# A change to a kernel

A Trainium2 kernel in raw Bass. Each change is traced through the code before it is run; then its result is given, and at the end why.

## The inputs

From the reference program:

~~~python
kernel_name = 'mk_seq_postln_d1_jaxref_r8_6734e9'
~~~

The reference program's inputs, by name, type and shape:

~~~text
L0_attn_x: float32 [8, 256, 128]
L0_attn_Wq: float32 [128, 128]
L0_attn_bq: float32 [128]
L0_attn_Wk: float32 [128, 8]
L0_attn_bk: float32 [8]
L0_attn_Wv: float32 [128, 8]
L0_attn_bv: float32 [8]
L0_attn_Wo: float32 [128, 128]
L0_attn_bo: float32 [128]
L0_ffn_g1: float32 [128]
L0_ffn_g2: float32 [128]
L0_ffn_wq: float32 [128, 1024]
L0_ffn_wk: float32 [128, 256]
L0_ffn_wv: float32 [128, 256]
L0_ffn_wo: float32 [1024, 128]
L0_ffn_router_w: float32 [128, 8]
L0_ffn_router_b: float32 [8]
L0_ffn_w1: float32 [8, 128, 256]
L0_ffn_w2: float32 [8, 128, 256]
L0_ffn_w3: float32 [8, 256, 128]
~~~

## The kernel

This version passes the check below. Parts that the changes do not touch are left out, as marked.

~~~python
from contextlib import ExitStack
import numpy as np
import concourse.bass as bass
from concourse import mybir
F32 = mybir.dt.float32
F32R = mybir.dt.float32r
BF16 = mybir.dt.bfloat16
ALU = mybir.AluOpType
ACT = mybir.ActivationFunctionType
AX = mybir.AxisListType
P = 128
NB, T, C = 8, 256, 128
NT = T // P
NTILES = NB * NT
H = 16
DA = C // H
DB = 64
HKV = 4
G = H // HKV
E, HID = 8, 256
CAP = NB * T // E
EPS_LN, EPS_RMS = 1e-5, 1e-6
NEG = -1e30
PASSES = [(0, NTILES - 2 * NT), (NTILES - 2 * NT, NTILES)]
PARTS = PASSES
COUNT = [hi - lo + E - 1 for lo, hi in PASSES]
START = [0, COUNT[0]]
ROWS = P * 4 * E
assert P * sum(COUNT) < ROWS
GROUPS = [(i, list(range(START[i] + k, START[i] + min(k + 2, COUNT[i])))) for i in range(2) for k in range(0, COUNT[i], 2)]
NG = len(GROUPS)
NG0 = (COUNT[0] + 1) // 2
CHUNKS_X = [[(START[i] + k, START[i] + min(k + 4, COUNT[i])) for k in range(0, COUNT[i], 4)] for i in range(2)]
GATHERS = [(0, 6), (6, 12), (12, 16)]
FINAL = PASSES
QA = DA * (H + 1)
QB = (H + HKV) * DB
DIAG0, OFF, DIAG1 = 0, 1, 2
BLOCKS = {DIAG0: (0, 0), OFF: (0, 1), DIAG1: (1, 1)}
CHUNKS = [(DIAG0, 0), (DIAG0, 1), (OFF, 0), (DIAG1, 0), (OFF, 1), (DIAG1, 1)]
KINDS_A = [DIAG0, OFF, DIAG1]
CHUNKS_A = [(kind, half) for kind in KINDS_A for half in range(2)]
NCH = len(CHUNKS)
ORDER = [("TA", "tv0"), ("TA", "tv1"), ("MA", "am0"), ("MA", "am1"), ("MB", "bm0"), ("MB", "bm1"),
         ("TA", "ot0"), ("TA", "ot1"), ("SB", "bv0"), ("MA", "am2"), ("MA", "am3"), ("TA", "ao0"), ("TA", "ao1"),
         ("MB", "bm2"), ("MB", "bm3"), ("SB", "bv1"), ("SB", "sm0"), ("MA", "am4"), ("MA", "am5"),
         ("MB", "bm4"), ("MB", "bm5"), ("SB", "bv2"), ("MA", "am6"), ("MA", "am7"), ("MA", "nm0"), ("PB", "bx"),
         ("TB", "bo0"), ("TB", "bo1"), ("MA", "am8"), ("MA", "am9"), ("MB", "bm6"), ("MB", "bm7"),
         ("PB", "p00"), ("PB", "p01"), ("PB", "p02"), ("SB", "bv3"), ("SB", "sm1"),
         ("MA", "am10"), ("MA", "am11"), ("MA", "nm1"), ("MB", "bm8"), ("MB", "bm9"),
         ("PB", "p10"), ("PB", "p11"), ("PB", "p12"), ("PA", "ax"), ("MB", "bm10"), ("MB", "bm11"), ("MB", "nmT"),
         ("PA", "qkv"), ("TB", "xfT"), ("SA", "av0"), ("PB", "r00"), ("PB", "r01"), ("PB", "r02"), ("TB", "lg"),
         ("PB", "r10"), ("PB", "r11"), ("PB", "r12"), ("SA", "av1"),
         ("PA", "qT0"), ("PA", "qT1"), ("PA", "kT0"), ("PA", "kT1")]
AHEAD = {"PA": 4, "MA": 3, "SA": 3, "TA": 2, "PB": 2, "MB": 1, "SB": 0, "TB": -1}
FIRST = -AHEAD["PA"]
AT_LAST = {"bv0": ["bv0", "cnt0"], "sm0": ["ws00", "ws01", "rk0"], "bv3": [], "sm1": ["ws10", "ws11", "bv3"]}
BETWEEN = {(0, 1): ["bo0", "bo1"], (2, 1): ["xfT"], (3, 0): ["lg"], (4, 0): ["cnt1"], (5, 0): ["rk1"]}
def stages(step):
    return {x for x, a in AHEAD.items() if 0 <= step + a < NB}
class Ring:
    def __init__(self, banks):
        self.banks, self.at = banks, {}
        for step in range(FIRST, NB):
            for stage, name in ORDER:
                if stage in stages(step):
                    for n in AT_LAST.get(name, [name]) if step == NB - 1 else [name]:
                        self.add(step, n)
        self.add(NB, "xg0")
        for n in range(NG + 1):
            for name in BETWEEN.get((n, 0), []) + [f"ht{n - 1}"] * (n > 0) + [f"xg{n + 1}"] * (n + 1 < NG) \
                    + [f"dn{n - 2}"] * (n > 1) + BETWEEN.get((n, 1), []):
                self.add(NB, name)
        self.add(NB, f"dn{NG - 1}")
    def add(self, step, name):
        self.at[step, name] = len(self.at)
    def bank(self, step, name):
        return self.at[step, name] % self.banks
    def full(self, step, name):
        return self.at[step, name] + 1
    def freed(self, step, name):
        return self.at[step, name] // self.banks
RING = Ring(4)
def consts():
    pos = np.arange(T, dtype=np.float32).reshape(NT, P)
    def freq(d, n):
        return (np.float32(1.0) / np.float32(10000.0) ** (np.arange(0, d, 2, dtype=np.float32) / np.float32(d)))
    fa = freq(DA, DA // 2)
    ang = pos[:, :, None] * fa[None, None, :]
    ca = np.concatenate([np.cos(ang), -np.cos(ang)], -1)
    sa = np.concatenate([np.sin(ang), np.sin(ang)], -1)
    fb = (np.float32(10000.0) ** (-np.arange(0, DB, 2, dtype=np.float32) / np.float32(DB))).astype(np.float32)
    ang = (pos[:, :, None] * fb[None, None, :]).astype(np.float32)
    cb = np.concatenate([np.cos(ang), np.cos(ang)], -1)
    sb = np.concatenate([-np.sin(ang), np.sin(ang)], -1)
    rot = np.concatenate([x.transpose(1, 0, 2).reshape(P, -1) for x in (ca, sa, cb, sb)], 1)
    p = np.arange(P)
    tri = (p[:, None] <= p[None, :]).astype(np.float32)
    iota = np.tile(np.arange(E, dtype=np.float32), (P, 1))
    spare = ROWS + np.arange(NTILES)[None, :] * P + np.arange(P)[:, None] + 1
    full_tiles = np.tile(P * np.arange(4, dtype=np.float32), (P, 1))
    before = np.tile(np.tri(E, k=-1, dtype=np.float32).reshape(1, -1), (P, 1))
    places = np.tile(np.arange(sum(COUNT), dtype=np.float32), (P, 1))
    f = np.concatenate([np.eye(P), rot, iota + 1, E - iota, np.ones((P, P)), spare, full_tiles, before, places], 1) \
# ... lines 105 to 116 left out
CF_FULL = CF_SPARE + NTILES
CF_BEFORE, CF_PLACES = CF_FULL + 4, CF_FULL + 4 + E * E
# ... lines 119 to 133 left out
def build(nc, x, Wq, bq, Wk, bk, Wv, bv, Wo, bo, g1, g2, wq, wk, wv, wo, router_w, router_b,
          w1, w2, w3, cf, cb, out):
    with ExitStack() as ctx:
# ... lines 137 to 146 left out
        def sem(name):
            return ctx.enter_context(nc.semaphore(name))
# ... lines 149 to 159 left out
        spare = cft[:, CF_SPARE:CF_SPARE + NTILES]
        full_tiles = cft[:, CF_FULL:CF_FULL + 4]
        before = cft[:, CF_BEFORE:CF_BEFORE + E * E].rearrange("p (e f) -> p e f", e=E)
# ... lines 163 to 178 left out
        x_all = sb("x_all", [P, NTILES, C])
        x1_all = sb("x1_all", [P, NTILES, C])
# ... lines 181 to 185 left out
        lg_all = sb("lg_all", [P, NTILES, E])
# ... lines 187 to 209 left out
        rda = sb("rda", [P, NT, H])
        va = [sb(f"va{u}", [P, NT, RG]) for u in range(2)]
        vb = [sb(f"vb{u}", [P, NT, HKV, DB]) for u in range(2)]
        pvb = [sb(f"pvb{u}", [P, HKV // 2, NT, 512]) for u in range(2)]
        smb = sb("smb", [P, NT, 512])
        flat2 = sb("flat2", [P, E * HID])
        flat0, flat1 = (b[:, :, :, :].rearrange("p a b c -> p (a b c)") for b in pvb)
        qz = flat2[:, 0:NT * H * RG].rearrange("p (t h r) -> p t h r", t=NT, h=H)
        oa_tok = flat2[:, NT * H * RG:NT * H * RG + NT * C].rearrange("p (t h d) -> p t h d", t=NT, h=H)
        prod_a = flat2[:, NT * (H * RG + C):NT * (H * RG + C + 2 * QA)].rearrange("p (i t k) -> p i t k", i=2, t=NT)
        w12_flat = pt[:, 2:4].rearrange("p a h t -> p (a h t)")
        w12 = w12_flat.rearrange("p (e w n) -> p e w n", e=E, w=2)
        w3_flat = flat0[:, 0:E * HID // P * C]
        w3s = flat0[:, 0:E * HID // P * C].rearrange("p (e k c) -> p e k c", e=E, k=HID // P)
        zeros = flat1[:, 0:4 * C]
        flat_q = qkr[:, :, :].rearrange("p t n -> p (t n)")
        xe = [flat_q[:, 0:COUNT[0] * C].rearrange("p (t c) -> p t c", c=C),
              flat1[:, 0:COUNT[1] * C].rearrange("p (t c) -> p t c", c=C)]
        ysb = flat_q[:, COUNT[0] * C:COUNT[0] * C + 4 * C].rearrange("p (a t c) -> p a t c", a=2, c=C)
        xgT = [xT_a, xT_b]
        flat_p = [pt[:, i].rearrange("p h t -> p (h t)") for i in range(2)]
        yg = [flat_p[i][:, 0:(hi - lo) * C].rearrange("p (t c) -> p t c", c=C) for i, (lo, hi) in enumerate(PASSES)]
        gated, hid = (flat2[:, 1024 * i:1024 * (i + 1)].rearrange("p (a t n) -> p a t n", a=2, t=2) for i in range(2))
        hidT = pvs[:, :, :].rearrange("p a (t k c) -> p a t k c", t=2, k=HK)
        asb = prod[:, :, :].rearrange("p a (t n) -> p a t n", t=2)
        sums = sb("sums", [2 * H, P])
        oT = sb("oT", [P, HKV // 2, NT, G, P])
        y = sb("y", [P, NT, C])
        stat = sb("stat", [P, NT, 6])
        mv = sb("mv", [P, NT, 2])
        junk = sb("junk", [P, NT, C])
        xn = sb("xn", [P, NT, C])
        xf = sb("xf", [P, NT, C])
        xfT = sb("xfT", [P, T])
        class Root:
            def __init__(self, name):
                self.ss, self.v, self.ln, self.r0, self.a, self.r = (
                    sb(f"{name}_{x}", [P, NT]) for x in ("ss", "v", "ln", "r0", "a", "r"))
        root_a, root_p, root_t = Root("root_a"), Root("root_p"), Root("root_t")
        top = sb("top", [P, 2, NTILES])
        late = kz[:, :, :].rearrange("p t n -> p (t n)")
        oh, rt = (late[:, 2 * NTILES * E * i:2 * NTILES * E * (i + 1)].rearrange("p (k t e) -> p k t e", k=2, t=NTILES)
                  for i in range(2))
        rv = late[:, 4 * NTILES * E:5 * NTILES * E].rearrange("p (t e) -> p t e", t=NTILES)
        fstat = late[:, 5 * NTILES * E:5 * NTILES * E + 6 * NTILES].rearrange("p (t x) -> p t x", t=NTILES)
        oh_b = sb("oh_b", [P, 2, NTILES, E], BF16)
        ru = sb("ru", [P, 4, NTILES])
        slot = sb("slot", [P, 2, NTILES])
        sidx = sb("sidx", [P, NTILES], mybir.dt.uint32)
        gidx = sb("gidx", [P, NTILES], mybir.dt.uint32)
        tmap = sb("tmap", [P, sum(COUNT)], mybir.dt.int32)
        chosen = sb("chosen", [P, NTILES, E], BF16)
        over = late[:, 832:832 + 4 * E].rearrange("p (e j) -> p e j", e=E)
        pref = late[:, 864:864 + E * E].rearrange("p (e f) -> p e f", e=E)
        ended = late[:, 928:928 + COUNT[0] * E]
        held, first, last = (late[:, 1096 + E * i:1096 + E * (i + 1)] for i in range(3))
        ahead = late[:, 1120:1120 + COUNT[0]]
        fits, score = (late[:, at:at + 2 * NTILES].rearrange("p (k t) -> p k t", k=2) for at in (736, 1220))
        inv_t = sb("inv_t", [P, 512 // RG])
        wy, wx = (late[:, at:at + NTILES] for at in (768, 784))
        fmv = late[:, 1140:1140 + 2 * NTILES].rearrange("p (t k) -> p t k", k=2)
        froot = late[:, 1172:1172 + 3 * NTILES].rearrange("p (k t) -> p k t", k=3)
        carrier = sb("carrier", [P, 1])
        map_in, share_in, keep_in = sem("map_in"), sem("share_in"), sem("keep_in")
        ch_in = sem("ch_in")
        oh_in, e_in, chain_r = sem("oh_in"), sem("e_in"), sem("chain_r")
        up_full = sem("up_full")
# ... lines 277 to 286 stand in the diff
        wb_in = sem("wb_in")
        w12_in, w3_in = sem("w12_in"), sem("w3_in")
        wo_in = sem("wo_in")
        x0_in, x_in = sem("x0_in"), sem("x_in")
        prep = sem("prep")
        zeroed = sem("zeroed")
        full = sem("full")
        free = [sem(f"free{b}") for b in range(RING.banks)]
        sc_a, sc_b = sem("sc_a"), sem("sc_b")
        probs_a, probs_b = sem("probs_a"), sem("probs_b")
        xn_in = sem("xn_in")
        prod_in = sem("prod_in")
        rot_in = sem("rot_in")
        add_in = sem("add_in")
        v_in = sem("v_in")
        hi_in = sem("hi_in")
        kz_in = sem("kz_in")
        chain_k = sem("chain_k")
        chain_o = sem("chain_o")
        r_dma = [sem("r_dma0"), sem("r_dma1")]
        n_dma = sem("n_dma")
        s_dma = sem("s_dma")
        i_dma = sem("i_dma")
        b_dma = sem("b_dma")
        inv_in = sem("inv_in")
        oT_in = sem("oT_in")
        chain_a, chain_p, chain_t = sem("chain_a"), sem("chain_p"), sem("chain_t")
        var_a, var_p, var_t = sem("var_a"), sem("var_p"), sem("var_t")
        ln_a, ln_p, ln_t = sem("ln_a"), sem("ln_p"), sem("ln_t")
        r0_a, r0_p, r0_t = sem("r0_a"), sem("r0_p"), sem("r0_t")
        x1_in = sem("x1_in")
        z_in = sem("z_in")
        xf_in = sem("xf_in")
        xfa_in = sem("xfa_in")
        out_dma = sem("out_dma")
        def pt_b(kind):
            return pt[:, kind % 2]
        def pt_a(kind):
            return pt[:, 2 + kind % 2]
        def counted(part):
            lo, hi = PARTS[part]
            return ps_r[:, RING.bank(NB - (part == 0), f"cnt{part}"), 0:2 * (hi - lo) * E] \
                .rearrange("p (k t e) -> p k t e", k=2, t=hi - lo)
        def ranked(i):
            lo, hi = PASSES[i]
            return ps_r[:, RING.bank(NB - 1 + i, f"rk{i}"), 0:(hi - lo + 1) * E].rearrange("p (t e) -> p t e", e=E)
        def emptied(eng, s, name):
            eng.wait_ge(free[RING.bank(s, name)], RING.freed(s, name) + 1)
        def filled(eng, s, name):
            eng.wait_ge(full, RING.full(s, name))
            return RING.bank(s, name)
        block = ctx.enter_context(nc.Block())
        @block.sync
        def _(sp):
            nc.sync.dma_start(cft[:, 0:CF_FIRST], cf[:, 0:CF_FIRST]).then_inc(w_in, 16)
            nc.sync.dma_start(wa[:, 0:C], Wq).then_inc(w_in, 16)
            nc.sync.dma_start(wa[:, C:C + DA], Wk).then_inc(w_in, 16)
            nc.sync.dma_start(wa[:, C + DA:], Wv).then_inc(w_in, 16)
            sp.wait_ge(prep, 1)
            lo = 0
            for b in (bq, bk, bv, bo, router_b):
                hi = lo + b.shape[0]
                nc.sync.dma_start(bias[0:2 * RG + 1:RG, lo:hi], b[None, :].broadcast_to([3, hi - lo])).then_inc(w_in, 16)
                lo = hi
            nc.sync.dma_start(cbt[:, :], cb).then_inc(c_in, 16)
            nc.sync.dma_start(cft[:, CF_FIRST:], cf[:, CF_FIRST:]).then_inc(c_in, 16)
            nc.sync.dma_start(woa[:, :], Wo).then_inc(wo_in, 16)
            sp.wait_ge(wb_in, WB_IN)
            sp.wait_ge(zx_in, 1)
            nc.sync.dma_start(xs_dram[0:ROWS, :].rearrange("(e p j) c -> p e (j c)", e=E, p=P),
                              zeros.unsqueeze(1).broadcast_to([P, E, 4 * C])).then_inc(z_dma, 16)
            for i in range(2):
                nc.sync.dma_start(ys_dram[i][P * COUNT[i]:, :], zeros[0:1, 0:C]).then_inc(z_dma, 16)
            def divisors(s):
                sp.wait_ge(inv_sb, s)
                nc.sync.dma_start(inv_dram, sums[:, :]).then_inc(i_dma, 16)
                sp.wait_ge(i_dma, 16 * s)
                for b in range(2):
                    nc.sync.dma_start(oT[DB * b:DB * (b + 1)].rearrange("p k t g c -> p (k t g c)"),
                                      inv_dram[H * b:H * (b + 1), :].rearrange("(o h) c -> o (h c)", o=1)
                                      .broadcast_to([DB, H * P])) \
                        .then_inc(b_dma, 16)
            def row_of_max_a(s, t):
                emptied(sp, s, f"nm{t}")
                rows = qta[NROW::RG, :, P * t:P * (t + 1)]
                nc.sync.dma_start(rows.bitcast(F32), nega[t][:, :].bitcast(F32)).then_inc(r_dma[t], 16)
            for s in range(FIRST, NB):
                on = stages(s)
                if s + AHEAD["TA"] == NB:
                    sp.wait_ge(x1_in, NB)
                    for i, w in enumerate((w1, w2)):
                        nc.sync.dma_start(w12[:, :, i, :], w.rearrange("e c h -> c e h")).then_inc(w12_in, 16)
                if "TB" in on:
                    divisors(s)
                if "MA" in on:
                    row_of_max_a(s, 0)
                if "SB" in on and s < NB - 1:
                    emptied(sp, s, "sm1")
                    for b in range(2):
                        nc.sync.dma_start(sums[H * b:H * (b + 1), :], smb[RG * b::DB].rearrange("p t c -> p (t c)")) \
                            .then_inc(s_dma, 16)
                if "MA" in on:
                    row_of_max_a(s, 1)
                if "MB" in on:
                    emptied(sp, s, "nmT")
                    for t in range(NT):
                        nc.sync.dma_start(nrow[0:1, :, P * t:P * (t + 1)],
# ... lines 394 to 400 stand in the diff
                emptied(sp, NB, f"dn{n}")
                nc.sync.dma_start(rows(ys_dram[i], g[0] - START[i], g[-1] + 1 - START[i]), ysb[:, n % 2, 0:len(g), :]) \
                    .then_inc(ys_dma[n % 2], 16)
            for i, (lo, hi) in enumerate(FINAL):
                sp.wait_ge(fin_in, i + 1)
                nc.sync.dma_start(out.rearrange("b (t p) c -> p (b t) c", p=P)[:, lo:hi, :],
                                  z_all[:, lo:hi, :]).then_inc(out_dma, 16)
            sp.wait_ge(out_dma, 16 * len(FINAL))
        @block.gpsimd
        def _(pool):
            nc.gpsimd.memset(bias[:, :], 0.0).then_inc(prep, 1)
            nc.gpsimd.memset(ones3[:, :], 0.0).then_inc(zeroed, 1)
            nc.gpsimd.memset(oT[:, 0, 0, 0, 0:1], 0.0).then_inc(oT_in, 1)
            nc.gpsimd.memset(kz[:, :, :], 0.0).then_inc(zeroed, 1)
            for u in range(2):
                nc.gpsimd.memset(va[u][:, :, :], 0.0).then_inc(zeroed, 1)
            nc.gpsimd.memset(qz[:, :, :, :], 0.0)
            pool.wait_ge(zeroed, 4)
            nc.gpsimd.memset(kz[:, :, :].rearrange("p t (a r) -> p t a r", a=4)[:, :, :, NROW], 1.0)
            for u in range(2):
                ins = nc.gpsimd.memset(va[u][:, :, DA:DA + 1], 1.0)
            ins.then_inc(prep, 1)
            pool.wait_ge(c_in, C_IN)
            nc.gpsimd.tensor_copy(nrow[:, :, :].rearrange("p h (t c) -> p (h t) c", t=NT),
                                  kmask.unsqueeze(1).broadcast_to([P, H * NT, P])).then_inc(prep, 1)
            def spread_a(n):
                pool.wait_ge(chain_k, n + 1)
                both = qkr_a[:, :, 0:QA].rearrange("p t (h d) -> p t h d", d=DA)
                high = hr[:, :, :].bitcast(F32).rearrange("p t (h d) -> p t h d", d=DA)
                nc.gpsimd.tensor_tensor(qz[:, :, :, 2 * DA:3 * DA], both[:, :, 0:H, :], high[:, :, 0:H, :],
                                        ALU.subtract)
                for i in range(2):
                    nc.gpsimd.tensor_copy(qz[:, :, :, DA * i:DA * (i + 1)], high[:, :, 0:H, :])
                places = kz[:, :, :].rearrange("p t (a r) -> p t a r", a=4)
                one, hi_k = (x[:, :, H:, :].broadcast_to([P, NT, 4, DA]) for x in (both, high))
                for i in (0, 2):
                    nc.gpsimd.tensor_copy(places[:, :, :, DA * i:DA * (i + 1)], hi_k)
                nc.gpsimd.tensor_tensor(places[:, :, :, DA:2 * DA], one, hi_k, ALU.subtract).then_inc(kz_in, 1)
            def add_rotary(s, t):
                for i in range(3):
                    emptied(pool, s, f"p{t}{i}")
                    w = 512 if i < 2 else HKV * DB
                    part = qkr[:, t, 512 * i:512 * i + w]
                    nc.gpsimd.tensor_tensor(part, part, prod[:, (3 * t + i) % 2, 0:w], ALU.add).then_inc(add_in, 1)
            def scatter(i, lo, hi, src):
# ... lines 446 to 461 stand in the diff
                    pool.wait_ge(b_dma, 32 * s)
                    for k in range(HKV // 2):
                        ins = nc.gpsimd.tensor_tensor(
                            oT[:, k], pvb[1 - u][:, k, :, :].rearrange("p t (g c) -> p t g c", g=G), oT[:, k], ALU.mult)
                    ins.then_inc(oT_in, 1)
                if "PB" in on:
                    add_rotary(s, 0)
                    add_rotary(s, 1)
                if "PA" in on:
                    spread_a(s + AHEAD["PA"])
                if s == FIRST:
                    for z in range(2):
                        nc.gpsimd.memset(kdiag[z][:, :, :, :].bitcast(F32), 0.0).then_inc(zeroed, 1)
                    nc.gpsimd.memset(zeros, 0.0).then_inc(zx_in, 1)
                if "PB" in on:
                    pool.wait_ge(add_in, 6 * (s + 2) + 6)
                    if "SB" in on:
                        pool.wait_ge(full, RING.full(s, "sm1"))
                    nc.gpsimd.tensor_copy(vb[u][:, :, :, :].rearrange("p t k d -> p t (k d)"), qkr[:, :, QB:]) \
                        .then_inc(v_in, 1)
                if s == NB - 1:
                    pool.wait_ge(xfa_in, NB - 2)
                    scatter(0, *PASSES[0], xf_all)
                if "TB" in on:
# ... lines 486 to 499 stand in the diff
            pool.wait_ge(share_in, 2)
            keep_inputs(NTILES - 2 * NT, NTILES - NT, xf_all[:, NTILES - 2 * NT:, :])
            keep_inputs(NTILES - NT, NTILES, xf)
            for a in range(2):
                pool.wait_ge(ys_dma[a], 16 * ((NG0 + 1 - a) // 2))
            for k in range(*PASSES[0]):
                gather(k, 0, k // 6)
            for a in range(2):
                pool.wait_ge(ys_dma[a], 16 * ((NG + 1 - a) // 2))
            for k in range(*PASSES[1]):
                gather(k, 1, 2)
        @block.tensor
        def _(pe):
            order = iter(RING.at)
            def fill(s, name):
                assert next(order) == (s, name)
                b, f = RING.bank(s, name), RING.freed(s, name)
                if f > 0:
                    pe.wait_ge(free[b], f)
                return ps_r[:, b, :]
            def mask_rows(s, name, i):
                o = fill(s, name)
                heads = 4 if i < 4 else 2
                o = o.rearrange("p (h k) -> p h k", h=heads)
                nc.tensor.matmul(o[:, :, P * (i >= 4):], ident_b, qmask.unsqueeze(1).broadcast_to([P, heads, P]),
                                 start=True, stop=False, skip_group_check=True)
                return o
            def turn_x(s, name, x):
                o = fill(s, name)
                for t in range(NT):
                    mm = nc.tensor.transpose(o[:, P * t:P * (t + 1)], x[:, t, :], ident)
                mm.then_inc(full, 1)
            pe.wait_ge(prep, 2)
            pe.wait_ge(w_in, W_IN)
            pe.wait_ge(bias_in, BIAS_OPS)
            def project_out_a(s):
                for t in range(NT):
                    o = fill(s, f"ao{t}")
                    if t == 0:
                        emptied(pe, s, "ot0")
                        emptied(pe, s, "ot1")
                    nc.tensor.matmul(o[:, 0:C], oTa[:, P * t:P * (t + 1)], woa[:, :], start=True, stop=False)
                    nc.tensor.matmul(o[:, 0:C], ones3[:, :], bo3, start=False, stop=True).then_inc(full, 1)
            def scores_a(s, c):
                n = s + AHEAD["SA"]
                kind = KINDS_A[c]
                kt, qt = BLOCKS[kind]
                if n or c:
                    pe.wait_ge(probs_a, E_A * n + 2 * c)
                if c == 0 and s >= 0:
                    pe.wait_ge(probs_b, E_B * (s + 1))
                pe.wait_ge(r_dma[qt], 16 * (n + 1))
                o = [ps_st[:, a // 2, a % 2, :].rearrange("p (h t) -> p h t", h=4) for a in range(4)]
                for a in range(4) if kind != OFF else ():
                    nc.tensor.matmul(o[a], ident_b, kmask.unsqueeze(1).broadcast_to([P, 4, P]), start=True, stop=False)
                for a in range(4):
                    rows = slice(RG * a, RG * a + NROW + 1)
                    mm = nc.tensor.matmul(o[a], kta[rows, a, P * kt:P * (kt + 1)], qta[rows, :, P * qt:P * (qt + 1)],
                                          start=kind == OFF, stop=True, tile_position=(RG * a, 0))
                    if a % 2:
                        mm.then_inc(sc_a, 1)
            def values_a(s, qt):
                n = s + AHEAD["SA"]
                o = fill(s, f"av{qt}")
                if qt == 0:
                    emptied(pe, s - 1, "qkv")
# ... lines 566 to 652 left out
            def counts(part):
                lo, hi = PARTS[part]
                pe.wait_ge(oh_in, part + 1)
                fill(NB - (part == 0), f"cnt{part}")
                o = counted(part)
# ... lines 658 to 664 left out
            def ranks(i):
                lo, hi = PASSES[i]
# ... lines 667 to 882 left out
            def up(n, i, g):
# ... lines 884 to 886 left out
                for t, tile in enumerate(g):
                    mm = nc.tensor.matmul(ps_st[:, n % 2, t, :], xgT[n % 2][:, P * t:P * (t + 1)],
                                          w12_flat[:, bass.ds(expert[tile] * 2, 2 * HID)], start=True, stop=True)
# ... lines 890 to 897 left out
            def down(n, g):
                emptied(pe, NB, f"ht{n}")
                o = fill(NB, f"dn{n}")
                for t, tile in enumerate(g):
                    at = expert.pop(tile)
                    for k in range(HK):
                        mm = nc.tensor.matmul(o[:, C * t:C * (t + 1)], hidT[:, n % 2, t, k, :],
                                              w3_flat[:, bass.ds(at + C * k, C)], start=k == 0, stop=k == HK - 1)
# ... lines 906 to 939 left out
        def _(dve):
# ... lines 941 to 949 left out
            def mean_square(src, root, chain, at, var):
                for t in range(NT):
                    nc.vector.tensor_tensor_reduce(junk[:, t, :], src[:, t, :], src[:, t, :], 1.0, 0.0, ALU.mult,
# ... lines 953 to 984 left out
            def rotate_a(s):
# ... lines 986 to 993 left out
                src = ps_r[:, b, 0:NT * (QA + DA)].rearrange("p (t k) -> p t k", t=NT)
                m1, m2 = prod_a[:, 0], prod_a[:, 1]
                half = DA // 2
                nc.vector.tensor_tensor(heads(m1, 0, DA), heads(src, 0, DA), tab(0, 0, DA), ALU.mult)
                nc.vector.tensor_tensor(heads(m2, 0, half), heads(src, half, DA), tab(1, 0, half), ALU.mult)
                nc.vector.tensor_tensor(heads(m2, half, DA), heads(src, 0, half), tab(1, half, DA), ALU.mult) \
                    .then_inc(prod_in, 1)
                nc.vector.tensor_copy(va[n % 2][:, :, 0:DA], src[:, :, QA:]).then_inc(free[b], 1)
# ... lines 1002 to 1043 left out
            def rotate(s, t):
                n = s + AHEAD["PB"]
                for i in range(3):
# ... lines 1047 to 1058 left out
                    src, m2 = ps_r[:, b, 0:w], prod[:, (3 * t + i) % 2, 0:w]
                    if i == 2:
                        nc.vector.tensor_copy(qkr[:, t, QB:], ps_r[:, b, w:])
                    nc.vector.tensor_tensor(heads(qkr[:, t, 512 * i:512 * i + w], 0, DB), heads(src, 0, DB),
                                            tab(0, 0, DB), ALU.mult)
                    nc.vector.tensor_tensor(heads(m2, 0, half), heads(src, half, DB), tab(1, 0, half), ALU.mult)
                    nc.vector.tensor_tensor(heads(m2, half, DB), heads(src, 0, half), tab(1, half, DB),
                                            ALU.mult).then_inc(free[b], 1)
            def split(s, t):
                u, n = s % 2, s + AHEAD["PB"]
                for i in range(3):
# ... lines 1070 to 1072 left out
                    src = ps_r[:, b, :].rearrange("p (j t) -> p j t", j=4)
                    if i < 2:
                        ins = nc.vector.tensor_tensor(qlo[u][:, 4 * i:4 * i + 4, cols], src,
                                                      qhi[u][:, 4 * i:4 * i + 4, cols].bitcast(F32), ALU.subtract)
                    else:
                        for k in range(2):
                            half = slice(DB * k, DB * (k + 1))
                            ins = nc.vector.tensor_tensor(klo[u][half, :, cols], src[half, 0:2],
# ... lines 1081 to 1085 left out
            def step(s):
# ... lines 1087 to 1096 left out
                if s == NB - 1:
# ... lines 1098 to 1101 left out
                    shares(*PASSES[0], 1)
# ... lines 1103 to 1191 left out
            def first_choices(part):
                lo, hi = PARTS[part]
                n = hi - lo
                here = slice(lo, hi)
                emptied(dve, NB - 2 + 2 * part, "lg")
                src = lg_all[:, here, :]
                for k in range(2):
                    link(V.tensor_reduce(top[:, k, here], src, AX.X, ALU.max))
                    link(TT(rt[:, 0, here], src, top[:, k, here].unsqueeze(2).broadcast_to([P, n, E]), ALU.is_equal))
# ... lines 1201 to 1204 left out
                    if k == 0:
                        link(V.scalar_tensor_tensor(rt[:, 1, here], oh[:, 0, here], -3e38, lg_all[:, here, :],
                                                    ALU.mult, ALU.add))
                        src = rt[:, 1, here]
                link(V.tensor_copy(oh_b[:, :, here, :], oh[:, :, here, :]))
                TT(ru[:, 1, here], top[:, 1, here], top[:, 0, here], ALU.subtract).then_inc(oh_in, 1)
            def admit(part):
                lo, hi = PARTS[part]
                n = hi - lo
                here = slice(lo, hi)
                s = NB - (part == 0)
                b = filled(dve, s, f"cnt{part}")
                V.tensor_copy(rt[:, :, here], counted(part)).then_inc(free[b], 1)
                emptied(dve, s, f"cnt{part}")
# ... lines 1219 to 1238 left out
            def slots(i):
                lo, hi = PASSES[i]
                n, count = hi - lo, COUNT[i]
                here = slice(lo, hi)
                dve.wait_ge(ch_in, i + 1)
                b = filled(dve, NB - 1 + i, f"rk{i}")
                total = ranked(i)[:, n, :]
                link(TT(over[:, :, :], total.unsqueeze(2).broadcast_to([P, E, 4]),
                        full_tiles.unsqueeze(1).broadcast_to([P, E, 4]), ALU.is_gt))
                link(V.tensor_reduce(held, over[:, :, :], AX.X, ALU.add))
                link(TT(pref[:, :, :], held.unsqueeze(1).broadcast_to([P, E, E]), before, ALU.mult))
                link(V.tensor_reduce(first, pref[:, :, :], AX.X, ALU.add))
                link(V.tensor_scalar(last, first, float(P), float(P * START[i]), ALU.mult, ALU.add))
                TT(rt[:, 0, here], ranked(i)[:, 0:n, :], last.unsqueeze(1).broadcast_to([P, n, E]), ALU.add) \
                    .then_inc(free[b], 1)
                emptied(dve, NB - 1 + i, f"rk{i}")
                link(TT(rt[:, 0, here], rt[:, 0, here], chosen[:, here], ALU.mult))
                link(V.tensor_reduce(slot[:, 0, here], rt[:, 0, here], AX.X, ALU.max))
                link(V.scalar_tensor_tensor(slot[:, 1, here], slot[:, 0, here], 0.0, spare[:, here], ALU.is_equal, ALU.mult))
                V.scalar_tensor_tensor(sidx[:, here], slot[:, 0, here], -1.0, slot[:, 1, here], ALU.add, ALU.add) \
                    .then_inc(sc_in, 1)
                link(TT(last, first, held, ALU.add))
                e3 = ended[:, 0:count * E].rearrange("p (t e) -> p t e", e=E)
                link(TT(e3, places[:, 0:count].unsqueeze(2).broadcast_to([P, count, E]),
                        last.unsqueeze(1).broadcast_to([P, count, E]), ALU.is_ge))
                link(V.tensor_reduce(ahead[:, 0:count], e3, AX.X, ALU.add))
                V.tensor_scalar(tmap[:, START[i]:START[i] + count], ahead[:, 0:count], float(E - 1), float(HID),
                                ALU.min, ALU.mult).then_inc(map_in, 1)
                dve.wait_ge(sc_in, i + 1)
                link(V.tensor_scalar(slot[:, 1, here], slot[:, 0, here], 0.0, float(P * sum(COUNT[:i + 1]) + 1),
                                     ALU.is_equal, ALU.mult))
                link(V.scalar_tensor_tensor(gidx[:, here], slot[:, 0, here], float(-1 - P * START[i]), slot[:, 1, here], ALU.add, ALU.add))
            for s in range(FIRST, NB):
                step(s)
            def newton_root(v, a, r):
                I32 = mybir.dt.int32
                link(V.tensor_scalar(a.bitcast(I32), v.bitcast(I32), 1, None, ALU.logical_shift_right))
                link(V.tensor_scalar(r.bitcast(I32), a.bitcast(I32), -1, 0x5f3759df, ALU.mult, ALU.add))
                link(V.tensor_scalar(v, v, -0.5, None, ALU.mult))
                for _ in range(3):
                    link(TT(a, r, r, ALU.mult))
                    link(TT(a, a, v, ALU.mult))
                    link(V.scalar_tensor_tensor(r, a, 1.5, r, ALU.add, ALU.mult))
            def gate(n, g):
                dve.wait_ge(a_in, n + 1)
                if n > 1:
                    dve.wait_ge(hid_in, n - 1)
                t = len(g)
                TT(gated[:, n % 2, 0:t, :], asb[:, n % 2, 0:t, :], ps_st[:, n % 2, 0:t, HID:], ALU.mult) \
                    .then_inc(prod_e, 1)
            def take_hidden(n, g):
                b = filled(dve, NB, f"ht{n}")
                w = len(g) * HID
                V.tensor_copy(hidT[:, n % 2].rearrange("p t k c -> p (t k c)")[:, 0:w], ps_r[:, b, 0:w]) \
                    .then_inc(free[b], 1)
            def take_outputs(n, g):
                b = filled(dve, NB, f"dn{n}")
                if n > 1:
                    dve.wait_ge(ys_dma[n % 2], 16 * (n // 2))
                V.tensor_copy(ysb[:, n % 2, 0:len(g), :], ps_r[:, b, 0:len(g) * C].rearrange("p (t c) -> p t c", c=C)) \
                    .then_inc(free[b], 1)
            def add_kept(lo, hi, count):
                dve.wait_ge(keep_in, count)
                for k in range(lo, hi):
                    kept = xf[:, k - (NTILES - NT), :] if k >= NTILES - NT else xf_all[:, k, :]
                    ins = TT(z_all[:, k, :], z_all[:, k, :], kept, ALU.add)
                link(ins)
# ... lines 1306 to 1312 stand in the diff
                link(ins)
            def layernorm(f):
                lo, hi = FINAL[f]
                for i in range(lo, hi):
                    ins = V.bn_stats(fstat[:, i, :], z_all[:, i, :])
                link(ins)
                for i in range(lo, hi):
                    ins = V.bn_aggr(fmv[:, i, :], fstat[:, i, :])
                link(ins)
                fv, fa, fr = (froot[:, x, lo:hi] for x in range(3))
                link(V.tensor_scalar(fv, fmv[:, lo:hi, 1], EPS_LN, None, ALU.add))
                newton_root(fv, fa, fr)
                for i in range(lo, hi):
                    ins = V.tensor_scalar(z_all[:, i, :], z_all[:, i, :], fmv[:, i, 0:1], froot[:, 2, i:i + 1],
                                          ALU.subtract, ALU.mult)
                ins.then_inc(fin_in, 1)
            def between(n, half):
                if (n, half) == (0, 1):
                    residual(NB, NB - 1)
                    mean_square(y, root_t, chain_t, CHAIN_B * (NB - 1), var_t)
                if (n, half) == (1, 0):
                    dve.wait_ge(var_t, NB)
                    newton_root(root_t.v[:, :], root_t.a[:, :], root_t.r[:, :])
                    dve.wait_ge(xfa_in, NB - 1)
                    for t in range(NT):
                        ins = V.scalar_tensor_tensor(xf[:, t, :], y[:, t, :], root_t.r[:, t:t + 1], g2b[:, :],
                                                     ALU.mult, ALU.mult)
                    ins.then_inc(xf_in, 1)
                if (n, half) == (3, 0):
                    take_logits(NB, NB - 1)
                    first_choices(1)
                if (n, half) == (4, 0):
                    admit(1)
                if (n, half) == (5, 0):
                    slots(1)
                if (n, half) == (8, 1):
                    shares(*PASSES[1], 2)
                if (n, half) == (12, 1):
                    dve.wait_ge(z_in, NB)
                    add_kept(0, 6, 1)
                if (n, half) == (13, 1):
                    add_kept(6, 12, 1)
                if (n, half) == (14, 1):
                    add_kept(12, 16, 3)
                if (n, half) == (15, 1):
                    add_outputs(0)
            divide_values(NB - 1, 1)
            for n, (i, g) in enumerate(GROUPS):
                gate(n, g)
                between(n, 0)
                if n > 0:
                    take_hidden(n - 1, GROUPS[n - 1][1])
                if n > 1:
                    take_outputs(n - 2, GROUPS[n - 2][1])
                between(n, 1)
            take_hidden(NG - 1, GROUPS[NG - 1][1])
            take_outputs(NG - 2, GROUPS[NG - 2][1])
            take_outputs(NG - 1, GROUPS[NG - 1][1])
            add_outputs(1)
            layernorm(0)
            add_outputs(2)
            layernorm(1)
        @block.scalar
        def _(act):
            nc.scalar.dma_start(x_all[:, 0:NT, :], x[0].rearrange("(t p) c -> p t c", p=P)).then_inc(x0_in, 16)
            nc.scalar.preload_act_table_set("natural_log_exp_and_others")
# ... lines 1379 to 1445 left out
            def high_parts(s, t):
                u = s % 2
                for i in range(3):
                    b = filled(act, s, f"r{t}{i}")
                    src = ps_r[:, b, :].rearrange("p (j t) -> p j t", j=4)
                    cols = slice(P * t, P * (t + 1))
                    if i < 2:
                        ins = nc.scalar.activation(qhi[u][:, 4 * i:4 * i + 4, cols], src, ACT.Copy)
                    else:
                        for k in range(2):
                            half = slice(DB * k, DB * (k + 1))
                            ins = nc.scalar.activation(kdiag[u][half, :, k, cols], src[half, 0:2], ACT.Copy)
# ... lines 1458 to 1461 left out
            def step(s):
# ... lines 1463 to 1465 left out
                if s == 0:
                    act.wait_ge(z_dma, 48)
                exp(s, 0)
                exp(s, 1)
                if s == NB - 1:
                    weigh(*PASSES[0], 1)
# ... lines 1472 to 1541 left out
            for n, (i, g) in enumerate(GROUPS):
# ... lines 1543 to 1548 left out
                if n == 7:
                    nc.scalar.preload_act_table_set("natural_log_exp_and_others")
                    weigh(*PASSES[1], 2)
# ... lines 1552 to 1569 left out
~~~

## The check

Each version is built for the chip and then run in the instruction-level simulator with its race detector on. The run must end, and the outputs must be finite and agree with the reference within bounds. A version can fail by a data race, a semaphore race, a deadlock, NaN or inf, wrong values, a read of memory that it has not written, or a refusal by the build. The simulator fills memory that was never written with NaN and refuses most reads of bytes that still belong to an earlier tile.

## Change 1, to the kernel above

~~~diff
--- before.py
+++ after.py
@@ -277,10 +277,11 @@
         a_in = sem("a_in")
         prod_e = sem("prod_e")
         hid_in = sem("hid_in")
-        zx_in, z_dma, sc_in, sc_dma = sem("zx_in"), sem("z_dma"), sem("sc_in"), sem("sc_dma")
+        zx_in, z_dma, sc_in = sem("zx_in"), sem("z_dma"), sem("sc_in")
+        sc_dma = [sem("sc_dma0"), sem("sc_dma1")]
         xe_in = [[sem(f"xe_in{i}{k}") for k in range(len(CHUNKS_X[i]))] for i in range(2)]
         ys_dma = [sem("ys_dma0"), sem("ys_dma1")]
-        yg_in = [sem(f"yg_in{i}") for i in range(len(GATHERS))]
+        yg_in = [[sem(f"yg_in{i}{a}") for a in range(2)] for i in range(len(GATHERS))]
         chain_f, fin_in = sem("chain_f"), sem("fin_in")
         inv_sb = sem("inv_sb")
         w_in, c_in, bias_in = sem("w_in"), sem("c_in"), sem("bias_in")
@@ -394,7 +395,8 @@
                                           negmax[H * t:H * (t + 1), :]).then_inc(n_dma, 16)
             sp.wait_ge(oT_in, 1 + NB - 1)
             nc.sync.dma_start(w3s, w3.rearrange("e (k p) c -> p e k c", p=P)).then_inc(w3_in, 16)
-            sp.wait_ge(sc_dma, 16 * (PASSES[0][1] - PASSES[0][0]))
+            for a in range(2):
+                sp.wait_ge(sc_dma[a], 8 * (PASSES[0][1] - PASSES[0][0]))
             for k, (lo, hi) in enumerate(CHUNKS_X[0]):
                 nc.sync.dma_start(xe[0][:, lo:hi, :], rows(xs_dram, lo, hi)).then_inc(xe_in[0][k], 16)
             for n, (i, g) in enumerate(GROUPS):
@@ -446,16 +448,24 @@
                 pool.wait_ge(sc_in, i + 1)
                 pool.wait_ge(z_dma, 48)
                 for k in range(lo, hi):
+                    if k > 1:
+                        pool.wait_ge(sc_dma[k % 2], 16 * (k // 2))
                     nc.gpsimd.indirect_dma_start(xs_dram[:, :], bass.IndirectOffsetOnAxis(sidx[:, k:k + 1], 0),
-                                                 src[:, k - lo, :], None).then_inc(sc_dma, 16)
+                                                 src[:, k - lo, :], None).then_inc(sc_dma[k % 2], 16)
             def keep_inputs(lo, hi, src):
                 for k in range(lo, hi):
                     ins = nc.gpsimd.tensor_tensor(src[:, k - lo, :], src[:, k - lo, :],
                                                   wx[:, k:k + 1].broadcast_to([P, C]), ALU.mult)
                 ins.then_inc(keep_in, 1)
             def gather(k, i, f):
+                lo, hi = GATHERS[f]
+                if k > lo + 1:
+                    pool.wait_ge(yg_in[f][k % 2], 16 * ((k - lo) // 2))
+                elif lo > PASSES[i][0]:
+                    before = GATHERS[f - 1][1] - GATHERS[f - 1][0]
+                    pool.wait_ge(yg_in[f - 1][k % 2], 16 * (before // 2))
                 nc.gpsimd.indirect_dma_start(yg[i][:, k - PASSES[i][0], :], None, ys_dram[i][:, :],
-                                             bass.IndirectOffsetOnAxis(gidx[:, k:k + 1], 0)).then_inc(yg_in[f], 16)
+                                             bass.IndirectOffsetOnAxis(gidx[:, k:k + 1], 0)).then_inc(yg_in[f][k % 2], 16)
             for s in range(FIRST, NB):
                 on, u, m = stages(s), s % 2, s - 1
                 if "TB" in on:
@@ -486,14 +496,16 @@
                     pool.wait_ge(xf_in, m + 1)
                     nc.gpsimd.tensor_copy(xf_all[:, NT * m:NT * (m + 1), :], xf[:, :, :]).then_inc(xfa_in, 1)
             lo, hi = PASSES[0]
-            pool.wait_ge(sc_dma, 16 * (hi - lo))
+            for a in range(2):
+                pool.wait_ge(sc_dma[a], 8 * (hi - lo))
             pool.wait_ge(share_in, 1)
             keep_inputs(lo, hi, xf_all)
             pool.wait_ge(xfa_in, NB - 1)
             pool.wait_ge(xf_in, NB)
             scatter(1, NTILES - 2 * NT, NTILES - NT, xf_all[:, NTILES - 2 * NT:, :])
             scatter(1, NTILES - NT, NTILES, xf)
-            pool.wait_ge(sc_dma, 16 * NTILES)
+            for a in range(2):
+                pool.wait_ge(sc_dma[a], 8 * NTILES)
             for k, (lo, hi) in enumerate(CHUNKS_X[1]):
                 nc.gpsimd.dma_start(xe[1][:, lo - START[1]:hi - START[1], :], rows(xs_dram, lo, hi)) \
                     .then_inc(xe_in[1][k], 16)
@@ -1306,7 +1318,8 @@
             def add_outputs(part):
                 lo, hi = GATHERS[part]
                 i = part // 2
-                dve.wait_ge(yg_in[part], 16 * (hi - lo))
+                for a in range(2):
+                    dve.wait_ge(yg_in[part][a], 8 * (hi - lo))
                 for k in range(lo, hi):
                     ins = V.scalar_tensor_tensor(z_all[:, k, :], yg[i][:, k - PASSES[i][0], :], wy[:, k:k + 1],
                                                  z_all[:, k, :], ALU.mult, ALU.add)
~~~

### Trace

1. The hunks, in order.
 - Declarations: `sc_dma` becomes a list `sc_dma0`, `sc_dma1`; each of the three `yg_in` entries becomes a pair.
 - SP: the single wait before the `xe[0]` loads becomes two waits at `8 * (PASSES[0][1] - PASSES[0][0])`.
 - `scatter`: for `k > 1` a wait on `sc_dma[k % 2]` at `16 * (k // 2)`, and the increment goes to `sc_dma[k % 2]`.
 - `gather`: local `lo, hi`, waits on `yg_in[f][k % 2]` or on the previous group's pair, and the increment goes to `yg_in[f][k % 2]`.
 - Pool tail: two waits at `8 * (hi - lo)` and two at `8 * NTILES`.
 - DVE `add_outputs`: two waits at `8 * (hi - lo)`.
 - No buffer, bank, shape or index changes.

2. Constants. NB = 8 and NT = 2 give NTILES = 16 and `PASSES = [(0, 12), (12, 16)]`. `COUNT` is 12 + 7 = 19 and 4 + 7 = 11. Groups: 10 for the first pass and 6 for the second, so NG0 = 10 and NG = 16. `GATHERS` is (0,6), (6,12), (12,16). All lower bounds are even.

3. Declarations. Does every use of the old scalar follow the renaming? The printed uses are SP's wait, `scatter`, two Pool tail waits, `gather` and `add_outputs`; each is in the diff. No other printed line names `sc_dma` or `yg_in`. The names `sc_dma0` and `yg_in00` collide with none of the printed ones. Four semaphores are added; the printed list has under a hundred of the 256 on the core, of which some are reserved. Closed on the printed lines.

4. `scatter`, first trips. k = 0 issues on `sc_dma[0]` and k = 1 on `sc_dma[1]` with no new wait. k = 2 waits `sc_dma[0] >= 16`, which only scatter 0 can supply, since scatter 2 is not yet issued. k = 3 waits `sc_dma[1] >= 16`, supplied by scatter 1 alone. Middle: k = 7 waits `sc_dma[1] >= 48`, from scatters 1, 3 and 5. End of pass 0: k = 11 waits `sc_dma[1] >= 80`, from 1, 3, 5, 7 and 9.

5. Pass 1 uses the absolute k although `src` is indexed by `k - lo`. k = 12 waits `sc_dma[0] >= 96`, exactly the six even scatters of pass 0. k = 13 waits `sc_dma[1] >= 96`. k = 14, in the separate call with `xf`, waits `sc_dma[0] >= 112`: seven even ones, 0 to 12. k = 15 waits 112 on the other. Totals end at 128 each. At no time are two transfers in flight on one semaphore. The Trainium skill's DMA page warns that two DMAs sharing a semaphore can meet a threshold with partial counts; here each threshold names one set of increments.

6. The aggregate waits. SP wants 8 * 12 = 96 on both, which is six complete transfers each. Could a pass-1 scatter fill either count early? Scatter 12 is issued only after Pool has itself seen 96 on `sc_dma[0]`, and the Pool tail saw 96 on both before it, so no. The Pool tail's `8 * NTILES` is 128 = 16 * 8 on each. `keep_inputs` on `xf_all` is behind both 96s, so all twelve source reads have finished before it overwrites them. The later `keep_inputs` on tiles 12 to 15 is behind both 128s. Both protections equal the totals of the old single count (192 and 256).

7. Does blocking Pool inside `scatter` make a cycle? The call at `s == NB - 1` first waits `sc_in` and `z_dma`, as before. The new waits are on DMAs already issued from Pool, whose data and offsets (`sidx`, `xf_all`) are written by then. DMA engines do not wait on semaphores, so those transfers end without any further Pool instruction. What follows in that step, the `xf_all` copy that raises `xfa_in`, comes later but depends on nothing that it would have to precede: the scatters read tiles 0 to 11 and Pool waited `xfa_in` at NB - 2 before the call. No cycle.

8. `gather`, group 0: k = 0 and 1 fail `k > 1`, and `0 > PASSES[0][0] = 0` is false, so no wait. k = 2 waits `yg_in[0][0] >= 16`; k = 3 waits `yg_in[0][1] >= 16`; k = 4 and k = 5 wait 32 on each. Totals 48 each. Group 1, lo = 6: k = 6 and 7 are not above 7, and `6 > 0`, so the group size is 6 and the waits are `yg_in[0][0] >= 48` and `yg_in[0][1] >= 48`, reached by three gathers each. k = 8 has k - lo = 2 and waits `yg_in[1][0] >= 16`; k = 9 waits `yg_in[1][1] >= 16`; k = 11 waits 32. Parity of k equals parity of k - lo because lo is even.

9. Group 2: i = 1, lo = 12, `12 > PASSES[1][0] = 12` is false, so k = 12 and 13 go without a wait on fresh semaphores. k = 14 and 15 wait 16 on their own. Totals 32 each. All gathers are called from Pool with f = k // 6 (0 or 1) or 2, so the indices stay in range.

10. Does the name `before` inside `gather` spoil the mask `before` that `slots` reads? The assignment is in `gather`'s own function scope, and `slots` closes over the variable of `build`. Likewise `lo, hi` are local to `gather`, and its argument k comes from the outer loops. The new loops over `a` assign a name in the engine functions that no printed closure there reads before rebinding it. Harmless.

11. `add_outputs`: part 0 and part 1 wait 48 on both, part 2 waits 32 on both. These are exact totals, so every read of `yg` follows its landing.

12. Can the gather waits hold the end of the kernel? Pass-0 gathers follow `ys_dma` at 16 * 5 on each, supplied by groups 0 to 9; group 9's outputs are taken at n = 11. `add_outputs(0)` runs at n = 15, second half, and needs only group-0 gathers. The following `ys_dma` waits of 128 need groups 14 and 15, taken after `add_outputs(0)`; Pool's earlier new waits concern only its own gathers, so DVE is released first. Order holds. The `gidx` columns are read as before, and the new waits only delay the reads.

13. Weighing. The change narrows in-flight transfers to one per semaphore and alters no data path. The riskiest point is the cross-call count at k = 12 to 15, closed by `16 * (k // 2)` counting absolute even or odd scatters against `8 * NTILES = 128`. The forecast is that the run ends with the right values and no race.

Verdict before the run: it passes the check (chance of passing: 95 in 100).

### Result

The version passed the check. It also gave the right result on a Trainium2 chip.

## Why change 1 passed

A near version failed with a semaphore race:

~~~text
SemaphoreRace: Pool (I-466) waits for semaphore $114 sc_dma >= 16, which can be met by Pool (I-460) (incremented it to 16) and also by Pool (I-463) (incremented it to 32): on hardware the wait may pass after either.
~~~

From that version to this one (the hunks that bear on the fault; 5 others are left out):

~~~diff
--- before.py
+++ after.py
@@ -279,8 +278,9 @@
         prod_e = sem("prod_e")
         hid_in = sem("hid_in")
-        zx_in, z_dma, sc_in, sc_dma = sem("zx_in"), sem("z_dma"), sem("sc_in"), sem("sc_dma")
+        zx_in, z_dma, sc_in = sem("zx_in"), sem("z_dma"), sem("sc_in")
+        sc_dma = [sem("sc_dma0"), sem("sc_dma1")]
         xe_in = [[sem(f"xe_in{i}{k}") for k in range(len(CHUNKS_X[i]))] for i in range(2)]
         ys_dma = [sem("ys_dma0"), sem("ys_dma1")]
-        yg_in = [sem(f"yg_in{i}") for i in range(len(GATHERS))]
+        yg_in = [[sem(f"yg_in{i}{a}") for a in range(2)] for i in range(len(GATHERS))]
         chain_f, fin_in = sem("chain_f"), sem("fin_in")
         inv_sb = sem("inv_sb")
@@ -448,8 +449,8 @@
                 pool.wait_ge(z_dma, 48)
                 for k in range(lo, hi):
-                    if k - lo >= IN_FLIGHT:
-                        pool.wait_ge(sc_dma, 16 * (k - IN_FLIGHT + 1))
+                    if k > 1:
+                        pool.wait_ge(sc_dma[k % 2], 16 * (k // 2))
                     nc.gpsimd.indirect_dma_start(xs_dram[:, :], bass.IndirectOffsetOnAxis(sidx[:, k:k + 1], 0),
-                                                 src[:, k - lo, :], None).then_inc(sc_dma, 16)
+                                                 src[:, k - lo, :], None).then_inc(sc_dma[k % 2], 16)
             def keep_inputs(lo, hi, src):
                 for k in range(lo, hi):
@@ -458,10 +459,12 @@
                 ins.then_inc(keep_in, 1)
             def gather(k, i, f):
-                before = k - IN_FLIGHT
-                if before >= PASSES[i][0]:
-                    part = [lo <= before < hi for lo, hi in GATHERS].index(True)
-                    pool.wait_ge(yg_in[part], 16 * (before + 1 - GATHERS[part][0]))
+                lo, hi = GATHERS[f]
+                if k > lo + 1:
+                    pool.wait_ge(yg_in[f][k % 2], 16 * ((k - lo) // 2))
+                elif lo > PASSES[i][0]:
+                    before = GATHERS[f - 1][1] - GATHERS[f - 1][0]
+                    pool.wait_ge(yg_in[f - 1][k % 2], 16 * (before // 2))
                 nc.gpsimd.indirect_dma_start(yg[i][:, k - PASSES[i][0], :], None, ys_dram[i][:, :],
-                                             bass.IndirectOffsetOnAxis(gidx[:, k:k + 1], 0)).then_inc(yg_in[f], 16)
+                                             bass.IndirectOffsetOnAxis(gidx[:, k:k + 1], 0)).then_inc(yg_in[f][k % 2], 16)
             for s in range(FIRST, NB):
                 on, u, m = stages(s), s % 2, s - 1
~~~

The riskiest place is a throttle wait in the middle of a stream of DMAs. The near version kept one `sc_dma` and waited `pool.wait_ge(sc_dma, 16 * (k - IN_FLIGHT + 1))`. With `IN_FLIGHT` at 2 (its line is not printed, but the two increments in the message fit that value), at k = 2 that asks for 16 while scatters 0 and 1 are both in flight, so either can supply it. The message says so: the wait for `sc_dma >= 16` "can be met by Pool (I-460)" and "also by Pool (I-463)"; likely these are scatters 0 and 1.

This version waits `pool.wait_ge(sc_dma[k % 2], 16 * (k // 2))` and increments `sc_dma[k % 2]`. At k = 2 only scatter 0 has touched `sc_dma[0]`; at k = 12 the 96 needs all six even scatters. Each of these waits asks for the whole of what has been issued on its semaphore, so one set of increments meets it.

`gather` has the same form: k = 6 and 7 wait 48, the full total of the earlier pair, and k = 8 waits 16 on `yg_in[1][0]`, touched by gather 6 alone.

The rule comes from the message; the DMA page of the Trainium skill supports it: two DMAs in flight on one semaphore can meet a threshold before the first has landed.

The trace in hindsight. The forecast was right. Steps 4 and 5 decided it: each threshold equals everything issued so far on that semaphore. Step 8 did the same for gathers. Step 7's claim that transfers end without further Pool instructions is borne out by the run ending. Step 12 holds: DVE waits at n = 15 for group-0 gathers, which need Pool; of the `ys_dma` counts those need only groups 0 to 9, so DVE is released before Pool's `ys_dma` waits of 128 can be met, and no cycle arises there. Step 3's renaming check and semaphore count covered only the printed lines; the pass settles the rest.

To carry over. When a wait is added between DMAs that share a semaphore, check that every increment on that semaphore which its threshold does not count is ordered after the wait or after the increments that it counts; with two transfers in flight, alternate two semaphores and recount the totals at every later wait.
